# A change to a kernel

A Trainium2 kernel in Tile for eight cores. Each change is traced through the code before it is run; then its result is given, and at the end why.

## The inputs

From the reference program:

~~~python
kernel_name = 'mk_metaformer_d1_conv_nchw128_3f357b'
~~~

The reference program's inputs, by name, type and shape, before any split over the cores:

~~~text
x: bfloat16 [64, 128, 28, 28]
L0_conv_th_w: bfloat16 [32, 128]
L0_conv_th_s: bfloat16 [32]
L0_conv_th_b: bfloat16 [32]
L0_conv_ph_w: bfloat16 [32, 128]
L0_conv_ph_s: bfloat16 [32]
L0_conv_ph_b: bfloat16 [32]
L0_conv_ggs_w: bfloat16 [196, 1568]
L0_conv_ggs_s: bfloat16 [196]
L0_conv_ggs_b: bfloat16 [196]
L0_conv_gxs_w: bfloat16 [32, 128]
L0_conv_gxs_s: bfloat16 [32]
L0_conv_gxs_b: bfloat16 [32]
L0_conv_ws1_w: bfloat16 [49, 197]
L0_conv_ws1_s: bfloat16 [49]
L0_conv_ws1_b: bfloat16 [49]
L0_conv_ws2_w: bfloat16 [1, 49]
L0_conv_ws2_s: bfloat16 [1]
L0_conv_ws2_b: bfloat16 [1]
L0_conv_thc_w: bfloat16 [196, 784]
L0_conv_thc_s: bfloat16 [196]
L0_conv_thc_b: bfloat16 [196]
L0_conv_phc_w: bfloat16 [196, 784]
L0_conv_phc_s: bfloat16 [196]
L0_conv_phc_b: bfloat16 [196]
L0_conv_ggc_w: bfloat16 [32, 256]
L0_conv_ggc_s: bfloat16 [32]
L0_conv_ggc_b: bfloat16 [32]
L0_conv_gxc_w: bfloat16 [196, 784]
L0_conv_gxc_s: bfloat16 [196]
L0_conv_gxc_b: bfloat16 [196]
L0_conv_wc1_w: bfloat16 [8, 33]
L0_conv_wc1_s: bfloat16 [8]
L0_conv_wc1_b: bfloat16 [8]
L0_conv_wc2_w: bfloat16 [1, 8]
L0_conv_wc2_s: bfloat16 [1]
L0_conv_wc2_b: bfloat16 [1]
L0_ffn_router_w: bfloat16 [128, 8]
L0_ffn_router_b: bfloat16 [8]
L0_ffn_expert_w: bfloat16 [8, 128, 128]
L0_ffn_expert_b: bfloat16 [8, 128]
~~~

## The kernel

This version passes the check below.

~~~python
import numpy as np
import concourse.bass as bass
import concourse.tile as tile
from concourse import mybir
from concourse.libnrt import PhysicalAddress, get_dma_mask_from_physical, logical_to_physical_core_id
BF = mybir.dt.bfloat16
F32 = mybir.dt.float32
AF = mybir.ActivationFunctionType
ALU = mybir.AluOpType
AX = mybir.AxisListType
C = 128
S = 784
CH = 112
NJ = 7
HF = 392
NB = 8
GB = 4
NE = 8
MESH = ("core_a", "core_b", "hbm")
def input_shard_spec():
    return {"x": (MESH, None, None, None)}
def kernel(tc, ins, outs):
    nc = tc.nc
    from contextlib import ExitStack
    es = ExitStack()
    with es:
        _body(es, tc, nc, ins, outs[0])
class Clock:
    def __init__(self):
        self.free = {k: 0.0 for k in "TVAGS"}
        self.ready, self.seen = {}, {}
        self.last = 0.0
    def cost(self, eng, name, out, ins):
        n = 1
        for d in out.shape[1:]:
            n *= d
        if name == "dma_start":
            return (0.5 if eng == "G" else 0.4), 2.0
        if eng == "T":
            k = min(ins[0].shape[0], 128) if ins else 128
            share = 0.25 if k <= 32 or out.shape[0] <= 32 else 0.5 if out.shape[0] <= 64 and k > 64 else 1.0
            return max(0.06, n * 0.0006 * share), 0.25
        if eng == "A":
            return 0.13 + n * 0.00083, 0.2
        if eng == "G":
            return (0.2 + n * 0.00055, 0.2) if name == "partition_broadcast" else (0.1 + n * 0.002, 0.2)
        per = 0.00104
        if all(a.dtype == BF for a in [out, *ins]) and name == "tensor_tensor":
            per = 0.00054
        return 0.07 + n * per, 0.13
    def note(self, eng, name, args, kw):
        aps = [a for a in [*args, *kw.values()] if hasattr(a, "tensor") and hasattr(a, "shape")]
        if not aps:
            return
        out = kw.get("out", aps[0])
        ins = [a for a in aps if a is not out]
        t = self.free[eng]
        for a in aps:
            if name != "dma_start" or a is not out:
                t = max(t, self.ready.get(a.tensor.name, 0.0))
            if eng != "T" and name != "dma_start":
                t = max(t, self.seen.get(a.tensor.name, 0.0))
        dur, lat = self.cost(eng, name, out, ins)
        self.free[eng] = t + dur
        self.ready[out.tensor.name] = t + (0.0 if eng == "T" and name == "matmul" else dur + lat)
        if eng == "T":
            self.seen[out.tensor.name] = t + dur + lat
        else:
            self.seen.pop(out.tensor.name, None)
        self.last = max(self.last, t + dur + (0.0 if eng == "T" else lat))
class Engine:
    def __init__(self, eng, tag, clock):
        self._eng, self._tag, self._clock = eng, tag, clock
    def __getattr__(self, name):
        fn = getattr(self._eng, name)
        if not callable(fn):
            return fn
        def call(*args, **kw):
            res = fn(*args, **kw)
            self._clock.note(self._tag, name, args, kw)
            return res
        return call
class Plan:
    TIE = 0.4
    def __init__(self, clock):
        self.clock, self.todo, self.live, self.done = clock, {}, {}, {}
    def add(self, name, gen, after=(), on="T", rank=0, at=0.0):
        self.todo[name] = (gen, list(after), on, rank, at)
    def run(self, until=None):
        while True:
            for name, (gen, after, on, rank, at) in list(self.todo.items()):
                if all(k in self.done for k in after):
                    t = max([self.done[k] for k in after], default=at)
                    self.live[name] = [t, on, rank, gen() if callable(gen) else gen]
                    del self.todo[name]
            if until is not None and all(k in self.done for k in until):
                return
            if not self.live:
                return
            start = {k: max(v[0], self.clock.free[v[1]]) for k, v in self.live.items()}
            first = min(start.values())
            name = min((k for k in start if start[k] <= first + self.TIE), key=lambda k: (self.live[k][2], start[k]))
            cur = self.live[name]
            self.clock.last = 0.0
            try:
                next(cur[3])
                cur[0] = max(cur[0], self.clock.last)
            except StopIteration:
                self.done[name] = max(cur[0], self.clock.last)
                del self.live[name]
def _body(es, tc, nc, ins, out):
    W = {}
    for k, v in ins.items():
        W[k.replace("L0_conv_", "").replace("L0_ffn_", "")] = v
    def pool(name, bufs):
        return es.enter_context(tc.tile_pool(name=name, bufs=bufs))
    const = pool("const", 1)
    xp = pool("xp", 1)
    dram = es.enter_context(tc.tile_pool(name="dram", bufs=1, space=bass.MemoryType.DRAM))
    psum = es.enter_context(tc.tile_pool(name="psum", bufs=8, space=bass.MemoryType.PSUM))
    def ps32(shape):
        return psum.tile(shape, F32, tag="ps", name="ps")
    def ps16(shape):
        return psum.tile(shape, BF, tag="ps", name="psb")
    clock = Clock()
    V, A, G, T, SY = (
        Engine(e, k, clock) for e, k in ((nc.vector, "V"), (nc.scalar, "A"), (nc.gpsimd, "G"), (nc.tensor, "T"), (nc.sync, "S"))
    )
    ET = mybir.EngineType
    order = tc.manual_schedule(engines={ET.PE, ET.DVE, ET.Activation, ET.Pool})
    order.__enter__()
    smp = pool("smp", 2)
    xsp = pool("xsp", 1)
    xcp = pool("xcp", 8)
    tpp = pool("tpp", 2)
    ttp = pool("ttp", 2)
    ptp = pool("ptp", 1)
    yp = pool("yp", 4)
    hp = pool("hp", 2)
    x1p = pool("x1p", 2)
    sbp = pool("sbp", 1)
    raw_cm = tc.tile_pool(name="raw", bufs=1)
    raw = raw_cm.__enter__()
    idf = const.tile([C, C], F32, name="idf")
    G.memset(idf[:], 0.0)
    G.affine_select(out=idf[:], in_=idf[:], compare_op=ALU.not_equal, fill=1.0, base=0, pattern=[[-1, C]], channel_multiplier=1)
    vra = const.tile([12, 196], BF, name="vra")
    vrb = const.tile([8, 392], BF, name="vrb")
    V.memset(vra[:], 0.0)
    V.memset(vrb[:], 0.0)
    idb = const.tile([C, C], BF, name="idb")
    V.tensor_copy(idb[:], idf[:])
    cent = const.tile([C, C], BF, name="cent")
    V.tensor_scalar(cent[:], idf[:], 1.0 / C, None, ALU.subtract)
    mcol = const.tile([C, 1], BF, name="mcol")
    V.memset(mcol[:], 1.0 / C)
    centf = const.tile([C, C], F32, name="centf")
    V.tensor_scalar(centf[:], idf[:], 1.0 / C, None, ALU.subtract)
    I32 = mybir.dt.int32
    def rsqrt(dst, v, shape):
        h = smp.tile(shape, I32, name="rsq_h")
        w = smp.tile(shape, F32, name="rsq_w")
        V.tensor_scalar(h[:], v.bitcast(I32), 1, None, ALU.logical_shift_right)
        V.tensor_scalar(h[:], h[:], -1.0, float(0x5F1FFFF9), ALU.mult, ALU.add)
        y = h[:].bitcast(F32)
        for it, (k, c) in enumerate(((-0.703952253, 1.6819139087), (-0.5, 1.5))):
            V.tensor_tensor(w[:], y, y, ALU.mult)
            V.scalar_tensor_tensor(w[:], w[:], k, v, ALU.mult, ALU.mult)
            V.scalar_tensor_tensor(dst if it else y, w[:], c, y, ALU.add, ALU.mult)
    x_d = W["x"][:].rearrange("b c h w -> b c (h w)")
    xt = []
    for b in range(NB):
        xt.append(xp.tile([C, S], BF, name=f"x{b}"))
    for b in range(GB):
        (A if b % 2 else SY).dma_start(out=xt[b][:], in_=x_d[b])
    thw = raw.tile([96, C], BF, name="thw")
    A.dma_start(out=thw[0:32, :], in_=W["th_w"][:])
    A.dma_start(out=thw[32:64, :], in_=W["ph_w"][:])
    A.dma_start(out=thw[64:96, :], in_=W["gxs_w"][:])
    def row(eng, t, i, lo, name, slo=0, n=None):
        v = W[name][:]
        n = n or v.shape[0] - slo
        eng.dma_start(out=t[i : i + 1, lo : lo + n], in_=v[slo : slo + n].unsqueeze(0))
    ggw_a = raw.tile([100, 2 * S], BF, name="ggw_a")
    ggw_b = raw.tile([96, 2 * S], BF, name="ggw_b")
    ws1 = raw.tile([49, 197], BF, name="ws1")
    SY.dma_start(out=ggw_a[:], in_=W["ggs_w"][0:100, :])
    SY.dma_start(out=ggw_b[:], in_=W["ggs_w"][100:196, :])
    SY.dma_start(out=ws1[:], in_=W["ws1_w"][:])
    def rowk(eng, i, name, k, st):
        v = W[name][:]
        n = v.shape[0]
        eng.dma_start(
            out=vra[i : i + 1, 0 : k * st].rearrange("o (a q) -> o a q", a=k)[:, :, 0:n],
            in_=v.unsqueeze(0).unsqueeze(0).to_broadcast([1, k, n]),
        )
    for i, nm in enumerate(("th", "ph", "gxs")):
        rowk(G, 2 * i, nm + "_s", 4, 32)
        rowk(G, 2 * i + 1, nm + "_b", 4, 32)
    gsb = const.tile([C, 196], BF, name="gsb")
    G.dma_start(out=gsb[:], in_=W["ggs_s"][:].partition_broadcast(C))
    row(G, vra, 7, 0, "ggs_b")
    rowk(G, 8, "ws1_s", 2, 64)
    rowk(G, 9, "ws1_b", 2, 64)
    for q in range(2):
        G.dma_start(out=vra[10 + q : 11 + q, 64 * q : 64 * q + 49], in_=W["ws2_w"][:])
    sig4 = const.tile([C, 4], BF, name="sig4")
    for b in range(GB, NB):
        SY.dma_start(out=xt[b][:], in_=x_d[b])
    for i, nm in enumerate(("ws2_s", "ws2_b", "wc2_s", "wc2_b")):
        SY.dma_start(out=sig4[:, i : i + 1], in_=W[nm][:].partition_broadcast(C))
    wtn = raw.tile([C, 5, S], BF, name="wtn")
    SY.dma_start(out=wtn[:, 0, :], in_=W["thc_w"][0:128, :])
    SY.dma_start(out=wtn[:, 1, :], in_=W["phc_w"][0:128, :])
    SY.dma_start(out=wtn[0:68, 2, :], in_=W["thc_w"][128:196, :])
    SY.dma_start(out=wtn[68:128, 2, :], in_=W["gxc_w"][0:60, :])
    SY.dma_start(out=wtn[0:68, 3, :], in_=W["phc_w"][128:196, :])
    SY.dma_start(out=wtn[68:128, 3, :], in_=W["gxc_w"][60:120, :])
    SY.dma_start(out=wtn[0:76, 4, :], in_=W["gxc_w"][120:196, :])
    for k, sfx in ((0, "_s"), (1, "_b")):
        row(SY, vrb, k, 0, "thc" + sfx)
        row(SY, vrb, k, 196, "gxc" + sfx, 0, 60)
        row(SY, vrb, 2 + k, 0, "phc" + sfx)
        row(SY, vrb, 2 + k, 196, "gxc" + sfx, 60)
        row(SY, vrb, 4 + k, 0, "ggc" + sfx)
        row(SY, vrb, 4 + k, 128, "wc1" + sfx)
    SY.dma_start(out=vrb[6:7, 0:8], in_=W["wc2_w"][:])
    ggcw = raw.tile([32, 256], BF, name="ggcw")
    SY.dma_start(out=ggcw[:], in_=W["ggc_w"][:])
    wc1 = raw.tile([8, 33], BF, name="wc1")
    SY.dma_start(out=wc1[:], in_=W["wc1_w"][:])
    ew = raw.tile([C, NE, C], BF, name="ew")
    SY.dma_start(out=ew[:], in_=W["expert_w"][:].rearrange("e d c -> d e c"))
    rw = const.tile([C, NE], BF, name="rw")
    SY.dma_start(out=rw[:], in_=W["router_w"][:])
    rb = const.tile([CH, NE], BF, name="rb")
    SY.dma_start(out=rb[:], in_=W["router_b"][:].partition_broadcast(CH))
    bj = const.tile([CH, NJ, C], BF, name="bj")
    G.memset(bj[:], 0.0)
    gtp = const.tile([CH, 2, NJ, C], BF, name="gtp")
    G.memset(gtp[:], 0.0)
    for j in range(NJ):
        SY.dma_start(out=bj[56 + j : 112 : 7, j, :], in_=W["expert_b"][:])
    def transpose_to(dst, src, p, f, eng="v"):
        t = ps16([f, p])
        T.transpose(t[:], src, idb[0:p, 0:p])
        (V.tensor_copy if eng == "v" else A.copy)(dst, t[:])
    thT = const.tile([C, 96], BF, name="thT")
    va_c = const.tile([C, 12], F32, name="va_c")
    va_g = const.tile([96, 12], F32, name="va_g")
    vb_c = const.tile([C, 3, 8], F32, name="vb_c")
    late = {}
    def setup_mid():
        ggT = const.tile([CH, 2, NJ, 196], BF, name="ggT")
        late["ggT"] = ggT
        transpose_to(thT[:], thw[:], 96, C)
        for hf in range(2):
            for blk, (src, n, o0) in enumerate(((ggw_a, 100, 0), (ggw_b, 96, 100))):
                t = ps16([CH, NJ, 128])
                for j in range(NJ):
                    T.transpose(t[:, j, 0:n], src[:, hf * S + j * CH : hf * S + (j + 1) * CH], idb[0:n, 0:n])
                A.copy(ggT[:, hf, :, o0 : o0 + n], t[:, :, 0:n])
                yield 0.5
        t = ps16([C, 12])
        T.transpose(t[:], vra[:, 0:128], idb[0:12, 0:12])
        V.tensor_copy(va_c[:], t[:])
        t = ps16([96, 12])
        T.transpose(t[:], vra[:, 100:196], idb[0:12, 0:12])
        V.tensor_copy(va_g[:], t[:])
        w1a = const.tile([100, 64], BF, name="w1a")
        w1b = const.tile([96, 64], BF, name="w1b")
        w1g = const.tile([C, GB, 64], BF, name="w1g")
        G.memset(w1a[:], 0.0)
        G.memset(w1b[:], 0.0)
        G.memset(w1g[:], 0.0)
        transpose_to(w1a[:, 0:49], ws1[:, 1:101], 49, 100)
        transpose_to(w1b[:, 0:49], ws1[:, 101:197], 49, 96)
        wrep = const.tile([49, C], BF, name="wrep")
        V.tensor_copy(wrep[:], ws1[:, 0:1].to_broadcast([49, C]))
        t = ps32([C, 49])
        T.matmul(t[:], lhsT=wrep[:], rhs=idb[0:49, 0:49], start=True, stop=True)
        for b in range(GB):
            V.tensor_scalar(w1g[32 * b : 32 * b + 32, b, 0:49], t[32 * b : 32 * b + 32, :], 1.0 / 32, None, ALU.mult)
        sig_c = const.tile([C, 4], F32, name="sig_c")
        V.tensor_scalar(sig_c[:], sig4[:], 0.5, None, ALU.mult)
        ws2k = const.tile([C, 2], BF, name="ws2k")
        V.tensor_copy(ws2k[:], va_c[:, 10:12])
        wc2k = const.tile([8, 1], BF, name="wc2k")
        late.update(w1a=w1a, w1b=w1b, w1g=w1g, sig_c=sig_c, ws2k=ws2k, wc2k=wc2k)
        yield 0.2
    def setup_late():
        tpx = const.tile([CH, NJ, 5, 128], BF, name="tpx")
        late["tpx"] = tpx
        for blk in range(5):
            n = 76 if blk == 4 else 128
            t = ps16([CH, NJ, 128])
            for j in range(NJ):
                T.transpose(t[:, j, 0:n], wtn[0:n, blk, j * CH : (j + 1) * CH], idb[0:n, 0:n])
            (A.copy if blk % 2 else V.tensor_copy)(tpx[:, :, blk, 0:n], t[:, :, 0:n])
            yield 0.5
        t = ps16([C, 3, 8])
        for k in range(3):
            n = 128 if k < 2 else 76
            T.transpose(t[0:n, k, :], vrb[:, 128 * k : 128 * k + n], idb[0:8, 0:8])
            V.tensor_copy(vb_c[0:n, k, :], t[0:n, k, :])
        V.tensor_copy(late["wc2k"][:], vb_c[0:8, 0, 6:7])
        gcT = const.tile([C, 2, 32], BF, name="gcT")
        late["gcT"] = gcT
        for hf in range(2):
            transpose_to(gcT[:, hf, :], ggcw[:, hf * 128 : (hf + 1) * 128], 32, 128)
        c1T = const.tile([32, 8], BF, name="c1T")
        late["c1T"] = c1T
        transpose_to(c1T[:], wc1[:, 1:33], 8, 32)
        crep = const.tile([8, C], BF, name="crep")
        V.tensor_copy(crep[:], wc1[:, 0:1].to_broadcast([8, C]))
        t = ps32([C, 8])
        T.matmul(t[:], lhsT=crep[:], rhs=idb[0:8, 0:8], start=True, stop=True)
        c1m = const.tile([C, 8], BF, name="c1m")
        V.tensor_scalar(c1m[:], t[:], 1.0 / 196, None, ALU.mult)
        c1g = const.tile([C, 8], BF, name="c1g")
        idx = const.tile([C, 8], F32, name="idx")
        G.memset(idx[:], 1.0)
        G.affine_select(out=idx[:], in_=idx[:], compare_op=ALU.is_ge, fill=0.0, base=-68, pattern=[[0, 8]], channel_multiplier=1)
        V.tensor_tensor(c1g[:], c1m[:], idx[:], ALU.mult)
        late["c1m"], late["c1g"] = c1m, c1g
        ec = const.tile([C, NE, C], BF, name="ec")
        late["ec"] = ec
        for hf in range(2):
            t = ps32([C, 512])
            T.matmul(t[:], lhsT=cent[:], rhs=ew[:].rearrange("d e c -> d (e c)")[:, hf * 512 : (hf + 1) * 512], start=True, stop=True)
            A.copy(ec[:].rearrange("d e c -> d (e c)")[:, hf * 512 : (hf + 1) * 512], t[:])
        t = ps32([C, 8])
        T.matmul(t[:], lhsT=cent[:], rhs=rw[:], start=True, stop=True)
        wcf = const.tile([C, 8], F32, name="wcf")
        V.tensor_copy(wcf[:], t[:])
        late["wcf"] = wcf
        for g in range(2):
            rm = const.tile([C, GB, 35], BF, name=f"rm{g}")
            wcb = wcf[:].unsqueeze(1).to_broadcast([C, GB, 8])
            V.tensor_copy(rm[:, :, 3:11], wcb)
            V.tensor_tensor(rm[:, :, 19:27], wcb, rm[:, :, 3:11], ALU.subtract)
            late[f"rm{g}"] = rm
        rbf = const.tile([CH, 8], F32, name="rbf")
        V.tensor_copy(rbf[:], rb[:])
        late["rbf"] = rbf
        yield 0.6
    stt, xsq, x2 = {}, {}, {}
    rst, x1t, sigt, xcs, at = {}, {}, {}, {}, {}
    def squares(g, eng):
        for i in range(GB):
            b = g * GB + i
            xsq[b] = xsp.tile([C, S], BF, name=f"xsq{b}")
            if eng is A:
                A.activation(xsq[b][:], xt[b][:], AF.Square)
            else:
                eng.tensor_tensor(xsq[b][:], xt[b][:], xt[b][:], ALU.mult)
            yield 0.2
    def a_stats(g):
        st = smp.tile([CH, GB, NJ, 2], F32, name="st")
        rs = smp.tile([CH, GB, NJ], F32, name="rs")
        stt[g], rst[g] = st, rs
        sp = ps32([CH, GB, NJ, 2])
        for i in range(GB):
            b = g * GB + i
            for k, src in enumerate((xt[b], xsq[b])):
                for j in range(NJ):
                    T.matmul(sp[:, i, j, k : k + 1], lhsT=src[:, j * CH : (j + 1) * CH], rhs=mcol[:], start=True, stop=True)
                yield 0.5
        V.tensor_copy(st[:], sp[:])
        va = smp.tile([CH, GB * NJ], F32, name="va")
        st2 = st[:].rearrange("p b j k -> p (b j) k")
        V.tensor_tensor(va[:], st2[:, :, 0], st2[:, :, 0], ALU.mult)
        V.tensor_tensor(va[:], st2[:, :, 1], va[:], ALU.subtract)
        V.tensor_scalar(va[:], va[:], 0.0, 1e-6, ALU.max, ALU.add)
        yield 0.3
        rsqrt(rs[:].rearrange("p b j -> p (b j)"), va[:], [CH, GB * NJ])
        yield 1.0
    def a_ln(g):
        rs = rst[g]
        xcs[g] = []
        x1 = x1p.tile([CH, NJ, GB, C], BF, name="x1")
        x1t[g] = x1
        def norm(i):
            b = g * GB + i
            for lo, hi in ((0, 4), (4, 7)):
                tp = ps32([CH, hi - lo, C])
                for j in range(lo, hi):
                    T.matmul(tp[:, j - lo, :], lhsT=xt[b][:, j * CH : (j + 1) * CH], rhs=cent[:], start=True, stop=True)
                V.tensor_tensor(x1[:, lo:hi, i, :], tp[:], rs[:, i, lo:hi].unsqueeze(2).to_broadcast([CH, hi - lo, C]), ALU.mult)
        def back(i):
            cp = ps16([C, S])
            for j in range(NJ):
                T.transpose(cp[:, j * CH : (j + 1) * CH], x1[:, j, i, :], idb[0:CH, 0:CH])
            c_ = xcp.tile([C, S], BF, name="xc")
            A.copy(c_[:], cp[:])
            xcs[g].append(c_)
        norm(0)
        yield 0.6
        for i in range(1, GB):
            norm(i)
            yield 0.6
            back(i - 1)
            yield 0.5
        back(GB - 1)
        yield 0.5
    def a_gate(g):
        ggT, w1a, w1b, w1g, sig_c, ws2k = (late[k] for k in ("ggT", "w1a", "w1b", "w1g", "sig_c", "ws2k"))
        xc = xcs[g]
        pr, tt = [], []
        def toks(p):
            tp = ps16([CH, NJ, C])
            for j in range(NJ):
                T.transpose(tp[:, j, :], pr[p][:, j * CH : (j + 1) * CH], idb[:])
            s_ = ttp.tile([CH, NJ, C], BF, name=f"tt{p}")
            V.tensor_copy(s_[:], tp[:])
            tt.append(s_)
        for p in range(3):
            t_ = tpp.tile([C, S], BF, name=f"proj{p}")
            for hf in range(2):
                pp = ps32([C, HF])
                for i in range(GB):
                    T.matmul(pp[32 * i : 32 * i + 32, :], lhsT=thT[:, 32 * p : 32 * p + 32], rhs=xc[i][:, hf * HF : (hf + 1) * HF], start=True, stop=True)
                A.activation(t_[:, hf * HF : (hf + 1) * HF], pp[:], AF.Relu, bias=va_c[:, 2 * p + 1 : 2 * p + 2], scale=va_c[:, 2 * p : 2 * p + 1])
                yield 0.4
            pr.append(t_)
            if p:
                toks(p - 1)
                yield 0.5
        pp = ps32([C, 2, 196])
        for k in range(2):
            for j in range(NJ):
                T.matmul(pp[:, k, :], lhsT=tt[1 - k][:, j, :], rhs=ggT[:, k, j, :], start=(j == 0), stop=(j == NJ - 1))
            yield 0.7
        pt = ptp.tile([C, 2, 196], BF, name="pt")
        V.tensor_tensor(pt[:], pp[:], gsb[:].unsqueeze(1).to_broadcast([C, 2, 196]), ALU.mult)
        yield 0.3
        ya = [yp.tile([100, S], BF, name="ya") for _ in range(GB)]
        yb = [yp.tile([96, S], BF, name="yb") for _ in range(GB)]
        hh = [hp.tile([C, S], BF, name="h") for _ in range(2)]
        def half(hf, pair):
            sl = slice(hf * HF, (hf + 1) * HF)
            pp = ps32([C, HF])
            for k in range(3):
                for q in range(2):
                    i = 2 * pair + q
                    lhs, rhs = ((w1a[:], ya[i][:, sl]), (w1b[:], yb[i][:, sl]), (w1g[:, i, :], pr[2][:, sl]))[k]
                    T.matmul(pp[64 * q : 64 * q + 64, :], lhsT=lhs, rhs=rhs, start=(k == 0), stop=(k == 2))
            A.activation(hh[pair][:, sl], pp[:], AF.Relu, bias=va_c[:, 9:10], scale=va_c[:, 8:9])
        for hf in range(2):
            sl = slice(hf * HF, (hf + 1) * HF)
            for blk, (n, o0) in enumerate(((100, 0), (96, 100))):
                gps = [ps32([n, HF]) for _ in range(GB)]
                for k in range(2):
                    for i in range(GB):
                        T.matmul(gps[i][:], lhsT=pt[32 * i : 32 * i + 32, k, o0 : o0 + n], rhs=pr[k][32 * i : 32 * i + 32, sl], start=(k == 0), stop=(k == 1))
                for i in range(GB):
                    dst = (ya, yb)[blk][i]
                    bias = (va_c, va_g)[blk][0:n, 7:8]
                    if i % 2:
                        A.activation(dst[:, sl], gps[i][:], AF.Relu, bias=bias)
                    else:
                        V.tensor_scalar(dst[:, sl], gps[i][:], bias, 0.0, ALU.add, ALU.max)
                yield 1.1
                if hf and not blk:
                    for pair in range(2):
                        half(0, pair)
                        yield 0.6
        for pair in range(2):
            half(1, pair)
            yield 0.6
        sp = ps32([CH, 2, NJ, 2])
        for pair in range(2):
            for j in range(NJ):
                T.matmul(sp[:, pair, j, :], lhsT=hh[pair][:, j * CH : (j + 1) * CH], rhs=ws2k[:], start=True, stop=True)
            yield 0.5
        sg = smp.tile([CH, GB, NJ], F32, name="sg")
        sigt[g] = sg
        A.activation(sg[:].rearrange("p (a q) j -> p a j q", q=2), sp[:], AF.Tanh, bias=sig_c[0:CH, 1:2], scale=sig_c[0:CH, 0:1])
        V.tensor_scalar(sg[:], sg[:], 0.5, 0.5, ALU.mult, ALU.add)
        yield 0.3
        av = smp.tile([CH, GB, NJ], F32, name="av")
        at[g] = av
        x1 = x1t[g]
        for lo, hi in ((0, 4), (4, 7)):
            for i in range(GB):
                V.tensor_tensor(x1[:, lo:hi, i, :], x1[:, lo:hi, i, :], sg[:, i, lo:hi].unsqueeze(2).to_broadcast([CH, hi - lo, C]), ALU.mult)
                yield 0.5
        V.tensor_tensor(av[:], rst[g][:], sg[:], ALU.mult)
    gates, ctx = {}, {}
    def b_gate(g):
        tpx, gcT, c1T, c1m, c1g, sig_c = (late[k] for k in ("tpx", "gcT", "c1T", "c1m", "c1g", "sig_c"))
        x1 = x1t[g]
        vcb = lambda blk, k, n: vb_c[0:n, blk // 2, 2 * (blk % 2 if blk < 4 else 1) + k : 2 * (blk % 2 if blk < 4 else 1) + k + 1]
        sb = []
        for blk in range(5):
            n = 76 if blk == 4 else 128
            pp = ps32([n, GB * C])
            for j in range(NJ):
                T.matmul(pp[:], lhsT=tpx[:, j, blk, 0:n], rhs=x1[:, j].rearrange("p b c -> p (b c)"), start=(j == 0), stop=(j == NJ - 1))
                if j % 2:
                    yield 0.5
            s_ = sbp.tile([n, GB, C], BF, name=f"sb{blk}")
            A.activation(s_[:].rearrange("p b c -> p (b c)"), pp[:], AF.Relu, bias=vcb(blk, 1, n), scale=vcb(blk, 0, n))
            sb.append(s_)
            yield 0.4
        t1, p1, t2, p2, x3 = sb
        gc = []
        for k in range(2):
            (l1, l2), (r1, r2) = ((t1, t2), (p1, p2)) if k == 0 else ((p1, p2), (t1, t2))
            pp = ps32([C, GB, C])
            for i in range(GB):
                T.matmul(pp[:, i, :], lhsT=l1[:, i, :], rhs=r1[:, i, :], start=True, stop=False)
                T.matmul(pp[:, i, :], lhsT=l2[0:68, i, :], rhs=r2[0:68, i, :], start=False, stop=True)
            s_ = sbp.tile([C, GB * C], BF, name=f"gc{k}")
            (A.copy if k == 0 else V.tensor_copy)(s_[:], pp[:].rearrange("p b c -> p (b c)"))
            gc.append(s_)
            yield 0.6
        cps = []
        def tr(i):
            cp = ps16([C, S])
            for j in range(NJ):
                T.transpose(cp[:, j * CH : (j + 1) * CH], x1[:, j, i, :], idb[0:CH, 0:CH])
            cps.append(cp)
        fl = "p b c -> p (b c)"
        pw = ps32([8, GB * C])
        T.matmul(pw[:], lhsT=c1g[:], rhs=t2[:].rearrange(fl), start=True, stop=False)
        T.matmul(pw[:], lhsT=c1g[:], rhs=p2[:].rearrange(fl), start=False, stop=False)
        T.matmul(pw[:], lhsT=c1m[0:76, :], rhs=x3[:].rearrange(fl), start=False, stop=False)
        yield 0.8
        pp = ps32([32, GB * C])
        T.matmul(pp[:], lhsT=gcT[:, 0, :], rhs=gc[1][:], start=True, stop=False)
        T.matmul(pp[:], lhsT=gcT[:, 1, :], rhs=gc[0][:], start=False, stop=True)
        gj = sbp.tile([32, GB * C], BF, name="gj")
        A.activation(gj[:], pp[:], AF.Relu, bias=vb_c[0:32, 0, 5:6], scale=vb_c[0:32, 0, 4:5])
        yield 0.6
        tr(0)
        yield 0.4
        T.matmul(pw[:], lhsT=c1T[:], rhs=gj[:], start=False, stop=True)
        h2 = sbp.tile([8, GB * C], BF, name="h2")
        A.activation(h2[:], pw[:], AF.Relu, bias=vb_c[0:8, 1, 5:6], scale=vb_c[0:8, 1, 4:5])
        yield 0.4
        tr(1)
        yield 0.6
        pp = ps32([C, GB])
        for i in range(GB):
            T.matmul(pp[:, i : i + 1], lhsT=h2[:, i * C : (i + 1) * C], rhs=late["wc2k"][:], start=True, stop=True)
        gg = smp.tile([C, GB], F32, name="gg")
        A.activation(gg[:], pp[:], AF.Tanh, bias=sig_c[:, 3:4], scale=sig_c[:, 2:3])
        V.tensor_scalar(gg[:], gg[:], 0.5, 0.5, ALU.mult, ALU.add)
        yield 0.3
        rm = late[f"rm{g}"]
        rq = smp.tile([C, GB, 2], BF, name="rq")
        fr = smp.tile([C, GB, 10], F32, name="fr")
        V.tensor_tensor(fr[:, :, 2:10], late["wcf"][:].unsqueeze(1).to_broadcast([C, GB, 8]), gg[:].unsqueeze(2).to_broadcast([C, GB, 8]), ALU.mult)
        V.tensor_scalar(fr[:, :, 0], gg[:], 1.0 / C, None, ALU.mult)
        V.scalar_tensor_tensor(fr[:, :, 1], gg[:], 1.0 / C, gg[:], ALU.mult, ALU.mult)
        A.activation(rq[:, :, 0], fr[:, :, 0], AF.Copy, scale=2.0)
        A.activation(rm[:, :, 1], fr[:, :, 0], AF.Copy, scale=2.0)
        A.copy(rq[:, :, 1], fr[:, :, 1])
        cen = ps32([C, GB, 10])
        T.matmul(cen[:], lhsT=centf[:], rhs=fr[:], start=True, stop=True)
        yield 0.8
        V.tensor_copy(rm[:, :, 11:19], cen[:, :, 2:10])
        V.tensor_tensor(rm[:, :, 2], cen[:, :, 1], fr[:, :, 1], ALU.add)
        V.tensor_tensor(rm[:, :, 27:35], cen[:, :, 2:10], rm[:, :, 11:19], ALU.subtract)
        A.copy(rm[:, :, 0], cen[:, :, 0])
        q = smp.tile([CH, GB, NJ, 21], F32, name="q")
        yield
        for i in range(GB):
            b = g * GB + i
            qp = ps32([CH, NJ, 37])
            for j in range(NJ):
                sl = slice(j * CH, (j + 1) * CH)
                T.matmul(qp[:, j, 2:37], lhsT=xt[b][:, sl], rhs=rm[:, i, :], start=True, stop=True)
                T.matmul(qp[:, j, 0:2], lhsT=xsq[b][:, sl], rhs=rq[:, i, :], start=True, stop=True)
            A.copy(q[:, i], qp[:, :, 0:21])
            V.tensor_tensor(q[:, i, :, 5:21], q[:, i, :, 5:21], qp[:, :, 21:37], ALU.add)
            yield 1.1
        ctx[g] = (gg, q, cps, tr)
    def mix(g, i):
        b = g * GB + i
        gg, q, cps, tr = ctx[g]
        x2[b] = x2p.tile([C, S], BF, name="x2")
        V.scalar_tensor_tensor(x2[b][:], cps[i][:], gg[:, i : i + 1], xt[b][:], ALU.mult, ALU.add)
    def route(g):
        q = ctx[g][1]
        H = GB // 2
        a = at[g]
        m, ex2 = stt[g][:, :, :, 0], stt[g][:, :, :, 1]
        sh = [CH, GB, NJ]
        hs = range(2)
        bs = [slice(h * H, (h + 1) * H) for h in hs]
        sh8 = [CH, H, NJ, 8]
        def sm(name, s=sh):
            return smp.tile(s, F32, name=name)
        two = lambda name, s: [smp.tile(s, F32, name=name) for _ in hs]
        L, k1, l2 = two("L", sh8), two("k1", sh8), two("l2", sh8)
        mq, t1, mean2, e2 = sm("mq", [CH, GB, NJ, 2]), sm("t1"), sm("mean2"), sm("e2")
        b8 = lambda ap: ap.unsqueeze(3).to_broadcast(sh8)
        V.tensor_tensor(mq[:], q[:, :, :, 3:5], m.unsqueeze(3).to_broadcast([CH, GB, NJ, 2]), ALU.mult)
        V.tensor_tensor(t1[:], a[:], q[:, :, :, 2], ALU.mult)
        V.tensor_tensor(mq[:], q[:, :, :, 0:2], mq[:], ALU.subtract)
        V.tensor_tensor(mean2[:], t1[:], m, ALU.add)
        V.tensor_tensor(e2[:], a[:], mq[:, :, :, 1], ALU.mult)
        V.tensor_tensor(mean2[:], mean2[:], mean2[:], ALU.mult)
        V.tensor_tensor(e2[:], e2[:], mq[:, :, :, 0], ALU.add)
        V.tensor_tensor(mean2[:], ex2, mean2[:], ALU.subtract)
        V.tensor_tensor(e2[:], e2[:], a[:], ALU.mult)
        V.tensor_tensor(L[0][:], q[:, bs[0], :, 13:21], b8(a[:, bs[0]]), ALU.mult)
        V.tensor_tensor(e2[:], e2[:], mean2[:], ALU.add)
        V.tensor_tensor(L[1][:], q[:, bs[1], :, 13:21], b8(a[:, bs[1]]), ALU.mult)
        V.tensor_scalar(e2[:], e2[:], 0.0, 1e-5, ALU.max, ALU.add)
        yield
        for h in hs:
            V.tensor_tensor(L[h][:], L[h][:], q[:, bs[h], :, 5:13], ALU.add)
        r2 = sm("r2")
        rsqrt(r2[:].rearrange("p b j -> p (b j)"), e2[:].rearrange("p b j -> p (b j)"), [CH, GB * NJ])
        yield
        f8 = lambda t_: t_[:].rearrange("p b j e -> p (b j) e")
        f1 = lambda t_: t_[:].rearrange("p b j -> p (b j)")
        for h in hs:
            V.tensor_tensor(L[h][:], L[h][:], b8(r2[:, bs[h]]), ALU.mult)
        for h in hs:
            V.tensor_tensor(f8(L[h]), f8(L[h]), late["rbf"][:].unsqueeze(1).to_broadcast([CH, H * NJ, 8]), ALU.add)
        mx1, mx2, th = (two(nm, [CH, H, NJ]) for nm in ("mx1", "mx2", "th"))
        for h in hs:
            V.tensor_reduce(f1(mx1[h]), f8(L[h]), AX.X, ALU.max)
        yield
        for h in hs:
            V.tensor_tensor(k1[h][:], L[h][:], b8(mx1[h][:]), ALU.is_equal)
        for h in hs:
            V.scalar_tensor_tensor(l2[h][:], k1[h][:], -1e30, L[h][:], ALU.mult, ALU.add)
        yield
        for h in hs:
            V.tensor_reduce(f1(mx2[h]), f8(l2[h]), AX.X, ALU.max)
        for h in hs:
            V.tensor_tensor(mx1[h][:], mx2[h][:], mx1[h][:], ALU.subtract)
            A.activation(th[h][:], mx1[h][:], AF.Tanh, scale=0.5)
        yield
        for h in hs:
            V.tensor_tensor(L[h][:], L[h][:], b8(mx2[h][:]), ALU.is_ge)
        for h in hs:
            V.scalar_tensor_tensor(k1[h][:], k1[h][:], -2.0, L[h][:], ALU.mult, ALU.add)
        yield
        for h in hs:
            V.scalar_tensor_tensor(k1[h][:], k1[h][:], 0.5, b8(th[h][:]), ALU.mult, ALU.mult)
        for h in hs:
            V.scalar_tensor_tensor(l2[h][:], L[h][:], 0.5, k1[h][:], ALU.mult, ALU.add)
        for h in hs:
            gt = smp.tile([CH, H, 2, NE, NJ], BF, name="gt")
            gv = gt[:].rearrange("p b k e j -> p b k j e")
            A.copy(gv[:, :, 1], l2[h][:])
            V.tensor_tensor(gv[:, :, 0], l2[h][:], b8(r2[:, bs[h]]), ALU.mult)
            if g and not h:
                dst = gtp[:].rearrange("p s j (q r) -> p j s q r", r=32)[:, :, :, :, 0]
                V.tensor_tensor(
                    dst, l2[h][:, 0].rearrange("p j (s q) -> p j s q", s=2), r2[:, 0].unsqueeze(2).unsqueeze(3).to_broadcast([CH, NJ, 2, 4]), ALU.mult
                )
            for i in range(H):
                gates[g * GB + h * H + i] = gt[:, i]
        yield
    def mixes(g):
        tr = ctx[g][3]
        for i in range(GB):
            if i >= 2:
                tr(i)
            mix(g, i)
            yield
    def warm():
        w = smp.tile([C, 4], BF, name="warm")
        G.partition_broadcast(w[:], idb[0:1, 0:4])
        yield
    gTs, gbs = {}, {}
    def f_front(b):
        tp = ps16([CH, CH])
        T.transpose(tp[:], gates[b].rearrange("p k e j -> p (k e j)"), idb[0:CH, 0:CH])
        gT = smp.tile([CH, CH], BF, name="gT", bufs=4)
        A.copy(gT[:], tp[:])
        gTs[b] = gT
        if b == GB:
            for s_ in range(2):
                tq = ps16([C, S])
                for j in range(NJ):
                    T.transpose(tq[:, j * CH : (j + 1) * CH], gtp[:, s_, j, :], idb[0:CH, 0:CH])
                A.copy(gq[:, s_, :], tq[:])
        else:
            gr = gr4[32 * (b % 4) : 32 * (b % 4) + 1, :]
            G.dma_start(out=gr.rearrange("o (p t) -> o p t", t=CH), in_=gT[0:56, :])
        yield
    def f_spread(b):
        gb = gbp.tile([C, NE, S], BF, name="gb")
        if b == GB:
            for q in range(4):
                G.partition_broadcast(gb[:, 2 * q : 2 * q + 2].rearrange("p e s -> p (e s)"), gq[32 * q : 32 * q + 1].rearrange("o s t -> o (s t)"))
        else:
            G.partition_broadcast(gb[:].rearrange("p e s -> p (e s)"), gr4[32 * (b % 4) : 32 * (b % 4) + 1, :])
        gbs[b] = gb
        yield
    def f_mul(b):
        gb = gbs[b]
        for lo in range(0, NE, 2):
            V.tensor_tensor(gb[:, lo : lo + 2], gb[:, lo : lo + 2], x2[b][:].unsqueeze(1).to_broadcast([C, 2, S]), ALU.mult)
            yield
    def f_back(b):
        gb, gT = gbs[b], gTs[b]
        slot = (lambda e: e // 2 + 4 * (e % 2)) if b == GB else (lambda e: e)
        ec = late["ec"]
        ot = op.tile([C, S], BF, name="ot")
        pps = [ps32([C, HF]) for _ in range(2)]
        sls = [slice(hf * HF, (hf + 1) * HF) for hf in range(2)]
        for hf in range(2):
            T.matmul(pps[hf][:], lhsT=idb[:], rhs=x2[b][:, sls[hf]], start=True, stop=False)
            for j in range(NJ):
                lo, hi = max(j * CH, hf * HF), min((j + 1) * CH, (hf + 1) * HF)
                if lo < hi:
                    T.matmul(pps[hf][:, lo - hf * HF : hi - hf * HF], lhsT=bj[:, j, :], rhs=gT[:, lo - j * CH : hi - j * CH], start=False, stop=False)
            yield
        for e0 in (0, 4):
            for hf in range(2):
                for e in range(e0, e0 + 4):
                    T.matmul(pps[hf][:], lhsT=ec[:, slot(e), :], rhs=gb[:, e, sls[hf]], start=False, stop=(e == NE - 1))
                if e0:
                    A.copy(ot[:, sls[hf]], pps[hf][:])
                yield
        exchange(b, ot)
        yield
    def chain(*gens):
        for g_ in gens:
            yield from g_
    out_v = out[:].rearrange("(r i) c h w -> i r c (h w)", r=8)
    def peers(arm):
        lg = arm.logical
        first = lg - lg % 8
        phys = [logical_to_physical_core_id(first + r, arm.node_id_4, trn_type="TRN2") for r in range(8)]
        masks = [get_dma_mask_from_physical(p, phys[0]) for p in phys]
        return lg % 8, PhysicalAddress.from_phys(phys[0]), masks
    def exchange(b, ot):
        rv = rvs[b]
        for arm in tc.SwitchCoreId([mybir.EngineType.Pool, mybir.EngineType.SP], n=256):
            r, to, masks = peers(arm)
            if r == 0:
                cc.wait_entry_barrier(synchronizes=[rv[:]])
                nc.sync.dma_start(out=out_v[b, 0], in_=ot[:])
                cc.wait_inc(cc.sems[b], sum(bin(m).count("1") for m in masks[1:]), acquire=[rv[:]], expected_ns=3000)
                for lo, hi in ((1, 3), (3, 5), (5, 7), (7, 8)):
                    nc.sync.dma_start(out=out_v[b, lo:hi], in_=rv[lo:hi])
            else:
                cc.remote_dma(rv[r], ot[:], remote_sem=cc.sems[b], pid=to.pnc, routing_id=to.rid, dma_engine_mask=masks[r])
    rvs = [dram.tile([8, C, S], BF, name=f"rv{b}") for b in range(NB)]
    plan = Plan(clock)
    plan.add("st0", chain(squares(0, V), a_stats(0), a_ln(0)), rank=1)
    plan.add("mid", setup_mid(), rank=2, at=6.0)
    plan.add("sq1", squares(1, A), on="A", at=5.0)
    plan.add("ga0", lambda: a_gate(0), after=["st0", "mid"], rank=3)
    plan.add("late", setup_late(), after=["mid"], rank=4)
    plan.add("st1", lambda: chain(a_stats(1), a_ln(1)), after=["st0", "sq1"], rank=6)
    plan.run(until=["mid", "late"])
    raw_cm.__exit__(None, None, None)
    def pool2(name, bufs):
        return es.enter_context(tc.tile_pool(name=name, bufs=bufs, reuse_waits="tile"))
    gbp = pool2("gbp", 3)
    gr4 = gbp.tile([C, NE * S], BF, name="gr4", bufs=1)
    gq = gbp.tile([C, 2, S], BF, name="gq", bufs=1)
    x2p = pool2("x2p", 8)
    op = pool2("op", 3)
    with tc.collective(replica_groups=[list(range(8))], shared_outs=[rv[:] for rv in rvs], sems=NB) as cc:
        plan.add("wm", warm(), on="G")
        plan.add("ga1", lambda: a_gate(1), after=["st1", "ga0"], rank=7)
        for g in range(2):
            plan.add(f"b{g}", lambda g=g: b_gate(g), after=[f"ga{g}"] + (["b0"] if g else []), rank=(5, 8)[g])
            plan.add(f"m{g}", lambda g=g: mixes(g), after=[f"b{g}"], on="V", rank=(13, 14)[g])
            plan.add(f"r{g}", lambda g=g: route(g), after=[f"b{g}"], on="V", rank=5)
            for i in range(GB):
                b = g * GB + i
                ago = lambda k, n: [f"{k}{b - n}"] if b >= n else []
                plan.add(f"fr{b}", lambda b=b: f_front(b), after=[f"r{g}"] + ago("sp", 4) + ago("fr", 1), rank=6)
                plan.add(f"sp{b}", lambda b=b: f_spread(b), after=[f"fr{b | 1}"] + ago("sp", 1) + ago("bk", 3), on="G", rank=12)
                plan.add(f"mu{b}", lambda b=b: f_mul(b), after=[f"sp{b}", f"m{g}"] + ago("mu", 1), on="V", rank=15)
                plan.add(f"bk{b}", lambda b=b: f_back(b), after=[f"mu{b}"] + ago("bk", 1), rank=16)
        plan.run()
        order.__exit__(None, None, None)
~~~

## The check

Each version is built for the chip and then run in the instruction-level simulator with its race detector on. The run must end, and the outputs must be finite and agree with the reference within bounds. A version can fail by a data race, a semaphore race, a deadlock, NaN or inf, wrong values, a read of memory that it has not written, or a refusal by the build. The simulator fills memory that was never written with NaN and refuses most reads of bytes that still belong to an earlier tile. Tile gives a tile its slot at its first write; tiles of one tag take their slots in the order in which the code first writes them, while other ready work may be reordered; a deadlock over slots is found when the kernel is built.

## Change 1, to the kernel above

~~~diff
--- before.py
+++ after.py
@@ -15,6 +15,7 @@
 HF = 392
 NB = 8
 GB = 4
+UB = 2
 NE = 8
 MESH = ("core_a", "core_b", "hbm")
 def input_shard_spec():
@@ -138,7 +139,7 @@
     yp = pool("yp", 4)
     hp = pool("hp", 2)
     x1p = pool("x1p", 2)
-    sbp = pool("sbp", 1)
+    sbp = pool("sbp", 2)
     raw_cm = tc.tile_pool(name="raw", bufs=1)
     raw = raw_cm.__enter__()
     idf = const.tile([C, C], F32, name="idf")
@@ -158,8 +159,8 @@
     V.tensor_scalar(centf[:], idf[:], 1.0 / C, None, ALU.subtract)
     I32 = mybir.dt.int32
     def rsqrt(dst, v, shape):
-        h = smp.tile(shape, I32, name="rsq_h")
-        w = smp.tile(shape, F32, name="rsq_w")
+        h = smp.tile(shape, I32, name=f"rsq_h{shape[1]}")
+        w = smp.tile(shape, F32, name=f"rsq_w{shape[1]}")
         V.tensor_scalar(h[:], v.bitcast(I32), 1, None, ALU.logical_shift_right)
         V.tensor_scalar(h[:], h[:], -1.0, float(0x5F1FFFF9), ALU.mult, ALU.add)
         y = h[:].bitcast(F32)
@@ -487,19 +488,21 @@
                 yield 0.5
         V.tensor_tensor(av[:], rst[g][:], sg[:], ALU.mult)
     gates, ctx = {}, {}
-    def b_gate(g):
+    def b_gate(u):
         tpx, gcT, c1T, c1m, c1g, sig_c = (late[k] for k in ("tpx", "gcT", "c1T", "c1m", "c1g", "sig_c"))
-        x1 = x1t[g]
+        g, i0 = u // 2, UB * (u % 2)
+        us = slice(i0, i0 + UB)
+        x1 = x1t[g][:, :, us]
         vcb = lambda blk, k, n: vb_c[0:n, blk // 2, 2 * (blk % 2 if blk < 4 else 1) + k : 2 * (blk % 2 if blk < 4 else 1) + k + 1]
         sb = []
         for blk in range(5):
             n = 76 if blk == 4 else 128
-            pp = ps32([n, GB * C])
+            pp = ps32([n, UB * C])
             for j in range(NJ):
                 T.matmul(pp[:], lhsT=tpx[:, j, blk, 0:n], rhs=x1[:, j].rearrange("p b c -> p (b c)"), start=(j == 0), stop=(j == NJ - 1))
                 if j % 2:
                     yield 0.5
-            s_ = sbp.tile([n, GB, C], BF, name=f"sb{blk}")
+            s_ = sbp.tile([n, UB, C], BF, name=f"sb{blk}")
             A.activation(s_[:].rearrange("p b c -> p (b c)"), pp[:], AF.Relu, bias=vcb(blk, 1, n), scale=vcb(blk, 0, n))
             sb.append(s_)
             yield 0.4
@@ -507,67 +510,57 @@
         gc = []
         for k in range(2):
             (l1, l2), (r1, r2) = ((t1, t2), (p1, p2)) if k == 0 else ((p1, p2), (t1, t2))
-            pp = ps32([C, GB, C])
-            for i in range(GB):
+            pp = ps32([C, UB, C])
+            for i in range(UB):
                 T.matmul(pp[:, i, :], lhsT=l1[:, i, :], rhs=r1[:, i, :], start=True, stop=False)
                 T.matmul(pp[:, i, :], lhsT=l2[0:68, i, :], rhs=r2[0:68, i, :], start=False, stop=True)
-            s_ = sbp.tile([C, GB * C], BF, name=f"gc{k}")
+            s_ = sbp.tile([C, UB * C], BF, name=f"gc{k}")
             (A.copy if k == 0 else V.tensor_copy)(s_[:], pp[:].rearrange("p b c -> p (b c)"))
             gc.append(s_)
             yield 0.6
-        cps = []
-        def tr(i):
-            cp = ps16([C, S])
-            for j in range(NJ):
-                T.transpose(cp[:, j * CH : (j + 1) * CH], x1[:, j, i, :], idb[0:CH, 0:CH])
-            cps.append(cp)
         fl = "p b c -> p (b c)"
-        pw = ps32([8, GB * C])
+        pw = ps32([8, UB * C])
         T.matmul(pw[:], lhsT=c1g[:], rhs=t2[:].rearrange(fl), start=True, stop=False)
         T.matmul(pw[:], lhsT=c1g[:], rhs=p2[:].rearrange(fl), start=False, stop=False)
         T.matmul(pw[:], lhsT=c1m[0:76, :], rhs=x3[:].rearrange(fl), start=False, stop=False)
         yield 0.8
-        pp = ps32([32, GB * C])
+        pp = ps32([32, UB * C])
         T.matmul(pp[:], lhsT=gcT[:, 0, :], rhs=gc[1][:], start=True, stop=False)
         T.matmul(pp[:], lhsT=gcT[:, 1, :], rhs=gc[0][:], start=False, stop=True)
-        gj = sbp.tile([32, GB * C], BF, name="gj")
+        gj = sbp.tile([32, UB * C], BF, name="gj")
         A.activation(gj[:], pp[:], AF.Relu, bias=vb_c[0:32, 0, 5:6], scale=vb_c[0:32, 0, 4:5])
         yield 0.6
-        tr(0)
-        yield 0.4
         T.matmul(pw[:], lhsT=c1T[:], rhs=gj[:], start=False, stop=True)
-        h2 = sbp.tile([8, GB * C], BF, name="h2")
+        h2 = sbp.tile([8, UB * C], BF, name="h2")
         A.activation(h2[:], pw[:], AF.Relu, bias=vb_c[0:8, 1, 5:6], scale=vb_c[0:8, 1, 4:5])
         yield 0.4
-        tr(1)
-        yield 0.6
-        pp = ps32([C, GB])
-        for i in range(GB):
+        pp = ps32([C, UB])
+        for i in range(UB):
             T.matmul(pp[:, i : i + 1], lhsT=h2[:, i * C : (i + 1) * C], rhs=late["wc2k"][:], start=True, stop=True)
-        gg = smp.tile([C, GB], F32, name="gg")
+        gg = smp.tile([C, UB], F32, name="gg")
         A.activation(gg[:], pp[:], AF.Tanh, bias=sig_c[:, 3:4], scale=sig_c[:, 2:3])
         V.tensor_scalar(gg[:], gg[:], 0.5, 0.5, ALU.mult, ALU.add)
         yield 0.3
-        rm = late[f"rm{g}"]
-        rq = smp.tile([C, GB, 2], BF, name="rq")
-        fr = smp.tile([C, GB, 10], F32, name="fr")
-        V.tensor_tensor(fr[:, :, 2:10], late["wcf"][:].unsqueeze(1).to_broadcast([C, GB, 8]), gg[:].unsqueeze(2).to_broadcast([C, GB, 8]), ALU.mult)
+        rm = late[f"rm{g}"][:, us]
+        rq = smp.tile([C, UB, 2], BF, name="rq")
+        fr = smp.tile([C, UB, 10], F32, name="fr")
+        V.tensor_tensor(fr[:, :, 2:10], late["wcf"][:].unsqueeze(1).to_broadcast([C, UB, 8]), gg[:].unsqueeze(2).to_broadcast([C, UB, 8]), ALU.mult)
         V.tensor_scalar(fr[:, :, 0], gg[:], 1.0 / C, None, ALU.mult)
         V.scalar_tensor_tensor(fr[:, :, 1], gg[:], 1.0 / C, gg[:], ALU.mult, ALU.mult)
         A.activation(rq[:, :, 0], fr[:, :, 0], AF.Copy, scale=2.0)
         A.activation(rm[:, :, 1], fr[:, :, 0], AF.Copy, scale=2.0)
         A.copy(rq[:, :, 1], fr[:, :, 1])
-        cen = ps32([C, GB, 10])
+        cen = ps32([C, UB, 10])
         T.matmul(cen[:], lhsT=centf[:], rhs=fr[:], start=True, stop=True)
         yield 0.8
         V.tensor_copy(rm[:, :, 11:19], cen[:, :, 2:10])
         V.tensor_tensor(rm[:, :, 2], cen[:, :, 1], fr[:, :, 1], ALU.add)
         V.tensor_tensor(rm[:, :, 27:35], cen[:, :, 2:10], rm[:, :, 11:19], ALU.subtract)
         A.copy(rm[:, :, 0], cen[:, :, 0])
-        q = smp.tile([CH, GB, NJ, 21], F32, name="q")
-        yield
-        for i in range(GB):
-            b = g * GB + i
+        q = smp.tile([CH, UB, NJ, 21], F32, name="q")
+        yield
+        for i in range(UB):
+            b = UB * u + i
             qp = ps32([CH, NJ, 37])
             for j in range(NJ):
                 sl = slice(j * CH, (j + 1) * CH)
@@ -576,18 +569,15 @@
             A.copy(q[:, i], qp[:, :, 0:21])
             V.tensor_tensor(q[:, i, :, 5:21], q[:, i, :, 5:21], qp[:, :, 21:37], ALU.add)
             yield 1.1
-        ctx[g] = (gg, q, cps, tr)
-    def mix(g, i):
-        b = g * GB + i
-        gg, q, cps, tr = ctx[g]
-        x2[b] = x2p.tile([C, S], BF, name="x2")
-        V.scalar_tensor_tensor(x2[b][:], cps[i][:], gg[:, i : i + 1], xt[b][:], ALU.mult, ALU.add)
-    def route(g):
-        q = ctx[g][1]
-        H = GB // 2
-        a = at[g]
-        m, ex2 = stt[g][:, :, :, 0], stt[g][:, :, :, 1]
-        sh = [CH, GB, NJ]
+        ctx[u] = (gg, q, x1)
+    def route(u):
+        q = ctx[u][1]
+        H = UB // 2
+        g, i0 = u // 2, UB * (u % 2)
+        us = slice(i0, i0 + UB)
+        a = at[g][:, us]
+        m, ex2 = stt[g][:, us, :, 0], stt[g][:, us, :, 1]
+        sh = [CH, UB, NJ]
         hs = range(2)
         bs = [slice(h * H, (h + 1) * H) for h in hs]
         sh8 = [CH, H, NJ, 8]
@@ -595,17 +585,17 @@
             return smp.tile(s, F32, name=name)
         two = lambda name, s: [smp.tile(s, F32, name=name) for _ in hs]
         L, k1, l2 = two("L", sh8), two("k1", sh8), two("l2", sh8)
-        mq, t1, mean2, e2 = sm("mq", [CH, GB, NJ, 2]), sm("t1"), sm("mean2"), sm("e2")
+        mq, t1, mean2, e2 = sm("mq", [CH, UB, NJ, 2]), sm("t1"), sm("mean2"), sm("e2")
         b8 = lambda ap: ap.unsqueeze(3).to_broadcast(sh8)
-        V.tensor_tensor(mq[:], q[:, :, :, 3:5], m.unsqueeze(3).to_broadcast([CH, GB, NJ, 2]), ALU.mult)
-        V.tensor_tensor(t1[:], a[:], q[:, :, :, 2], ALU.mult)
+        V.tensor_tensor(mq[:], q[:, :, :, 3:5], m.unsqueeze(3).to_broadcast([CH, UB, NJ, 2]), ALU.mult)
+        V.tensor_tensor(t1[:], a, q[:, :, :, 2], ALU.mult)
         V.tensor_tensor(mq[:], q[:, :, :, 0:2], mq[:], ALU.subtract)
         V.tensor_tensor(mean2[:], t1[:], m, ALU.add)
-        V.tensor_tensor(e2[:], a[:], mq[:, :, :, 1], ALU.mult)
+        V.tensor_tensor(e2[:], a, mq[:, :, :, 1], ALU.mult)
         V.tensor_tensor(mean2[:], mean2[:], mean2[:], ALU.mult)
         V.tensor_tensor(e2[:], e2[:], mq[:, :, :, 0], ALU.add)
         V.tensor_tensor(mean2[:], ex2, mean2[:], ALU.subtract)
-        V.tensor_tensor(e2[:], e2[:], a[:], ALU.mult)
+        V.tensor_tensor(e2[:], e2[:], a, ALU.mult)
         V.tensor_tensor(L[0][:], q[:, bs[0], :, 13:21], b8(a[:, bs[0]]), ALU.mult)
         V.tensor_tensor(e2[:], e2[:], mean2[:], ALU.add)
         V.tensor_tensor(L[1][:], q[:, bs[1], :, 13:21], b8(a[:, bs[1]]), ALU.mult)
@@ -614,7 +604,7 @@
         for h in hs:
             V.tensor_tensor(L[h][:], L[h][:], q[:, bs[h], :, 5:13], ALU.add)
         r2 = sm("r2")
-        rsqrt(r2[:].rearrange("p b j -> p (b j)"), e2[:].rearrange("p b j -> p (b j)"), [CH, GB * NJ])
+        rsqrt(r2[:].rearrange("p b j -> p (b j)"), e2[:].rearrange("p b j -> p (b j)"), [CH, UB * NJ])
         yield
         f8 = lambda t_: t_[:].rearrange("p b j e -> p (b j) e")
         f1 = lambda t_: t_[:].rearrange("p b j -> p (b j)")
@@ -647,24 +637,27 @@
         for h in hs:
             V.scalar_tensor_tensor(l2[h][:], L[h][:], 0.5, k1[h][:], ALU.mult, ALU.add)
         for h in hs:
-            gt = smp.tile([CH, H, 2, NE, NJ], BF, name="gt")
+            gt = smp.tile([CH, H, 2, NE, NJ], BF, name="gt", bufs=4)
             gv = gt[:].rearrange("p b k e j -> p b k j e")
             A.copy(gv[:, :, 1], l2[h][:])
             V.tensor_tensor(gv[:, :, 0], l2[h][:], b8(r2[:, bs[h]]), ALU.mult)
-            if g and not h:
+            if u == 2 and not h:
                 dst = gtp[:].rearrange("p s j (q r) -> p j s q r", r=32)[:, :, :, :, 0]
                 V.tensor_tensor(
                     dst, l2[h][:, 0].rearrange("p j (s q) -> p j s q", s=2), r2[:, 0].unsqueeze(2).unsqueeze(3).to_broadcast([CH, NJ, 2, 4]), ALU.mult
                 )
             for i in range(H):
-                gates[g * GB + h * H + i] = gt[:, i]
-        yield
-    def mixes(g):
-        tr = ctx[g][3]
-        for i in range(GB):
-            if i >= 2:
-                tr(i)
-            mix(g, i)
+                gates[u * UB + h * H + i] = gt[:, i]
+        yield
+    def mixes(u):
+        gg, q, x1 = ctx[u]
+        for i in range(UB):
+            b = UB * u + i
+            cp = ps16([C, S])
+            for j in range(NJ):
+                T.transpose(cp[:, j * CH : (j + 1) * CH], x1[:, j, i, :], idb[0:CH, 0:CH])
+            x2[b] = x2p.tile([C, S], BF, name="x2")
+            V.scalar_tensor_tensor(x2[b][:], cp[:], gg[:, i : i + 1], xt[b][:], ALU.mult, ALU.add)
             yield
     def warm():
         w = smp.tile([C, 4], BF, name="warm")
@@ -766,16 +759,16 @@
     with tc.collective(replica_groups=[list(range(8))], shared_outs=[rv[:] for rv in rvs], sems=NB) as cc:
         plan.add("wm", warm(), on="G")
         plan.add("ga1", lambda: a_gate(1), after=["st1", "ga0"], rank=7)
-        for g in range(2):
-            plan.add(f"b{g}", lambda g=g: b_gate(g), after=[f"ga{g}"] + (["b0"] if g else []), rank=(5, 8)[g])
-            plan.add(f"m{g}", lambda g=g: mixes(g), after=[f"b{g}"], on="V", rank=(13, 14)[g])
-            plan.add(f"r{g}", lambda g=g: route(g), after=[f"b{g}"], on="V", rank=5)
-            for i in range(GB):
-                b = g * GB + i
-                ago = lambda k, n: [f"{k}{b - n}"] if b >= n else []
-                plan.add(f"fr{b}", lambda b=b: f_front(b), after=[f"r{g}"] + ago("sp", 4) + ago("fr", 1), rank=6)
-                plan.add(f"sp{b}", lambda b=b: f_spread(b), after=[f"fr{b | 1}"] + ago("sp", 1) + ago("bk", 3), on="G", rank=12)
-                plan.add(f"mu{b}", lambda b=b: f_mul(b), after=[f"sp{b}", f"m{g}"] + ago("mu", 1), on="V", rank=15)
-                plan.add(f"bk{b}", lambda b=b: f_back(b), after=[f"mu{b}"] + ago("bk", 1), rank=16)
+        for u in range(NB // UB):
+            ago = lambda k, n, u=u: [f"{k}{u - n}"] if u >= n else []
+            plan.add(f"b{u}", lambda u=u: b_gate(u), after=[f"ga{u // 2}"] + ago("b", 1) + ago("m", 2) + ago("r", 2), rank=(5, 5.5, 8, 8.5)[u])
+            plan.add(f"m{u}", lambda u=u: mixes(u), after=[f"b{u}"], on="V", rank=(13, 14)[u // 2])
+            plan.add(f"r{u}", lambda u=u: route(u), after=[f"b{u}"] + ago("r", 1), on="V", rank=5)
+        for b in range(NB):
+            ago = lambda k, n, b=b: [f"{k}{b - n}"] if b >= n else []
+            plan.add(f"fr{b}", lambda b=b: f_front(b), after=[f"r{b // UB}"] + ago("sp", 4) + ago("fr", 1), rank=6)
+            plan.add(f"sp{b}", lambda b=b: f_spread(b), after=[f"fr{b | 1}"] + ago("sp", 1) + ago("bk", 3), on="G", rank=12)
+            plan.add(f"mu{b}", lambda b=b: f_mul(b), after=[f"sp{b}", f"m{b // UB}"] + ago("mu", 1), on="V", rank=15)
+            plan.add(f"bk{b}", lambda b=b: f_back(b), after=[f"mu{b}"] + ago("bk", 1), rank=16)
         plan.run()
         order.__exit__(None, None, None)
~~~

### Trace

1. The diff, in order.
   - `UB = 2` is new, so four units `u` of two images replace two groups in the second half.
   - `sbp` goes from 1 to 2 buffers.
   - The `rsqrt` scratch tags become `rsq_h28`/`rsq_w28` and `rsq_h14`/`rsq_w14`.
   - `b_gate(u)` takes the slice `us` of `x1t[g]` and `rm{g}`. Its `sb*`, `gc*`, `gj`, `h2`, `gg`, `rq`, `fr`, `cen` and `q` shrink by half. `tr` and `cps` go.
   - `route(u)` slices `at[g]` and `stt[g]`, with `H = 1`. `gt` gets `bufs=4`, and the `gtp` write is guarded by `u == 2 and not h`.
   - `mixes(u)` makes its own PSUM transposes.
   - The plan gets `b0..b3`, `m0..m3`, `r0..r3` with new `after` lists. `fr` and `mu` refer to `b // UB`.

2. Indices. For u=0, g=0 and `us` is 0:2; for u=1, 2:4; for u=2, g=1 and 0:2; for u=3, 2:4. `b = UB * u + i` gives 0,1 / 2,3 / 4,5 / 6,7, which equals g*4 + i0 + i. `x1[:, j]` is [112, 2, 128], contiguous inside a 512-element row, so `"p b c -> p (b c)"` merges to 256 columns. It matches `ps32([n, UB * C])`, 1024 bytes in one 2 KiB bank. The reads of `x1`, `xt`, `xsq` and `rm[:, i, :]` name the same images.

3. Are all 35 columns of `rm` written for each unit before the `qp` matmul? Columns 3:11 and 19:27 come from `setup_late`, for all four images. Columns 0, 1, 2, 11:19 and 27:35 come from this unit through `us`. Together they cover 0 to 34. `rm0` for u=1 touches images 2:4 only, and Tile tracks any overlap, so no NaN column remains.

4. `route` shapes. `a` is [112,2,7], `m` and `ex2` [112,2,7], `mq` [112,2,7,2]. With H=1, `bs` is 0:1 and 1:2, `sh8` is [112,1,7,8], and `f8` gives [112,7,8], matching `[CH, H * NJ, 8]`. `rsqrt` gets [112,14]. `gates[u * UB + h * H + i]` runs 0,1 up to 6,7. For u=2, h=0 the `gtp` write takes `l2[0][:, 0]` and `r2[:, 0]`, which is image 4, and `f_front` uses `gtp` at `b == GB` = 4. The special case still meets its image. Vector instructions that read `cen`, `qp` or `cp` in PSUM each have one PSUM tensor input; the Trainium skill's PSUM page says a second would read as zeros.

5. Space. `sbp` had nine tiles of 1024 bytes in one buffer, 9216 bytes; now nine of 512 in two, 9216. `q` falls from 2352 to 1176 bytes per slot. `gt` is 448×2 before and 224×4 now. The extra `rsq` tags add about two hundred bytes. `smp` shrinks overall.

6. Slots with two buffers. Does unit 2 take a slot whose reader is not yet emitted? `gg` of u=0 is read by `mixes(0)` and `q` by `route(0)`; `b2` carries `ago("m", 2) + ago("r", 2)`, hence m0 and r0 precede it. `sb*`, `gc*`, `gj`, `h2`, `rq` and `fr` are read only inside `b_gate`, and `b2` follows `b1`. The route scratch (`L`, `k1`, `mx1` and so on) takes two tiles per call, and `ago("r", 1)` keeps calls apart. These close.

7. `gt`, four slots, two per unit. r2 reuses the tiles of r0, read by the transposes of fr0 and fr1. Nothing in `r2`'s list names `fr1`. fr0 needs r0 only and fr1 needs fr0 and r0; both are one step on T with rank 6. b2 also needs r0, is rank 8 on the same engine, and has many T steps before r2 can begin. At equal T time rank 6 is picked first, so fr0 and fr1 are emitted before b2 ends. For r3, the tiles are those of r1, read by fr2 and fr3; b3 waits for b2, r1 and m1 and has rank 8.5, so the same order holds.

8. `gT`, four buffers. fr4 reuses the slot of fr0, whose last reader is `bk0`, and fr4 waits only for r2, sp0 and fr3. Could the `A.copy` of fr4 be emitted before bk0's bias matmuls and close a cycle through V? r2 comes after b2, which needs ga1 and m0. mu0 needs only sp0 and m0, and sp0 needs fr1, on the otherwise idle G at about 3.6 µs. The `gT` reads are bk0's first two steps. The old plan put the same `fr4` edge against r1 of the whole group; now r0, m0 and sp0 are available after half of the first group, while b2 still waits for ga1. mu0 therefore has the length of ga1's tail and b2 to run. Rank 16 defers bk0 only within 0.4 of the earliest start, and the activation waits in b2 exceed that. Even a late bk0 would only stall ACT unless V also waits on a later ACT result. The exact clock is not computed by hand, so a small possibility remains.

9. PSUM, eight banks under one tag. Tiles open across a yield: one from `b_gate` (a block's `pp`, or `pw`, or `cen`), two from `f_back`, and inside one `a_gate` step four `gps`. That is seven at most, and `b` units never overlap because of `ago("b", 1)`. The removed `cps` had held two banks until `mixes`; now each `cp` is written by T and read by V in the same step. Is `pw` disturbed by another accumulation? Two live tiles never share a bank, so another group's `start=True` clears no bits of `pw`, by the zero region in the Trainium skill's PSUM page. Pressure drops.

10. First reads. `x2[b]` is assigned in `mixes(u)`, and `mu{b}` waits for `m{b // UB}`; `bk` follows `mu`. `gates[b]` exists since `fr{b}` waits for `r{b // UB}`. `sp{b}` waits for `fr{b | 1}`, the odd image of the same unit, so no cycle appears in the plan: sp0 needs fr1, fr4 needs sp0, sp4 needs fr5 and bk1. Every `ago` binds its variable as a default. `exchange` is still called in order 0..7 by the `bk` chain, with the same `cc.sems[b]` per image, so semaphores are unchanged.

11. Weighing. Indices, shapes, initial bytes and slot readers agree, and space does not grow. The riskiest new access is the first write of `gt` in `route(2)`; it closes on `after=[f"r{b // UB}"]` with `rank=6` for `fr`, ahead of b2's rank 8 or more. The residue is a slot deadlock over `gT` by unlucky ordering, which the lines make unlikely. The forecast is a pass.

Verdict before the run: it passes the check (chance of passing: 79 in 100).

### Result

The version deadlocked.

~~~text
concourse.bass_interp.DeadlockException: Deadlock detected!
Tile gT_2474 (needed by I-2475, InstTensorCopy from kernel.py::80) is waiting for a slot of tag 'gT' (without tag= or offset=, a tile's tag is its name) of pool 'smp' (bufs=4); all of that tag's slots are held by gT_1508, gT_1632, gT_1654, gT_2442.
If the tiles on a line above must be live at the same time, raise bufs= for their tag or give some of them another tag.
Core 0, ins I-2476, InstDMACopy from kernel.py::80 deadlocked waiting for instruction I-2475, InstTensorCopy from kernel.py::80 to complete in instruction I-2476
Core 0, ins I-2479, InstActivation from kernel.py::80 deadlocked waiting for instruction I-2475, InstTensorCopy from kernel.py::80 to start in instruction I-2479
Core 0, ins I-2488, InstTensorTensor from kernel.py::80 deadlocked waiting for instruction
~~~

## Trying a fix

Step 8 weighed this `gT` fault and dismissed it. The DMA I-2476 waiting on copy I-2475 excludes `fr4`; gT_2474 is likely `fr5`'s, and gT_1508 likely `fr1`'s, whose last reader is `bk1`. `after` omits `bk{b - 4}`. Eight live-range slots must suffice, one per image, without reordering the plan.

~~~diff
--- before.py
+++ after.py
@@ -668,5 +668,5 @@
         tp = ps16([CH, CH])
         T.transpose(tp[:], gates[b].rearrange("p k e j -> p (k e j)"), idb[0:CH, 0:CH])
-        gT = smp.tile([CH, CH], BF, name="gT", bufs=4)
+        gT = smp.tile([CH, CH], BF, name="gT", bufs=NB)
         A.copy(gT[:], tp[:])
         gTs[b] = gT
~~~

`f_front` makes eight `gT` tiles in all, so with `bufs=NB` none waits for a reader in `f_back`. Each takes 224 bytes per partition, so four more add 896, less than the 2352 that the two halved `q` slots free. The plan's order should stay as it was. The remaining risk is a later slot cycle hidden by this one, such as `gt` or PSUM; the readers of those are emitted earlier. Chance of passing: 85 in 100.

The patched version passed the check.

The run confirms that the `gT` slots were the fault and that nothing it hid fails the check; it was not run on a chip. Which image held which slot was inferred. The patch cures the fault without a new plan edge, for 896 bytes per partition. The forecast's "the readers of those are emitted earlier" holds for `gt` by rank only, since no `after` list orders `r2` behind `fr1`. Adding `ago("bk", 4)` to `fr` would order the readers instead; that was not run.

## Why change 1 failed

The deciding rule, from the message and the code: a slot frees only after its tile's readers have run, and `manual_schedule` fixes the order of T, V, ACT and Pool, so those readers must not stand behind work that waits for the new tile. No plan edge ensured this before the change either. The old `fr4` to `fr7` waited for the whole-group `r1`, and the order planned then passed with the same four slots.

On a chip. The build stops while the instructions are being ordered, so no program exists and nothing reaches a chip.

The trace in hindsight. Step 8 reached the right tag and the missing edge, then let it go. It tested only "fr4 reuses the slot of fr0" and bk0. The same reasoning one image on, fr5 against bk1, was not tried, although `fr5` needs only `r2`, `sp1` and `fr4`, while `bk1` needs `mu1`, which at rank 15 yields to route and gate work.

"Even a late bk0 would only stall ACT unless V also waits on a later ACT result" was left unchecked: `f_mul` has V read what ACT and Pool work leads up to, `route` has ACT and V exchange tiles, and `b_gate` has T and V read ACT's outputs. The claim that b2's activation waits exceed 0.4 was not computed either.

Step 11 repeated this as "which the lines make unlikely". A rank is a preference in `Plan.run`, not an edge; the `after` list of `fr` shows no `bk` name, and that was printed. Step 7's closing also rests on ranks, but the patched version keeps those four `gt` slots and passes. Step 11 says that the `gt` write closes on `after=[f"r{b // UB}"]`, but that entry orders `fr` behind its own `r`, not `r2` behind `fr1`; only the emitted order does that. Step 9's list of open PSUM tiles leaves out the `sp` of `a_stats` and `a_gate`'s own `pp` and `sp`, which also stay open across a yield; the patched version passes with the same eight banks.

To carry over. When a change splits units under a fixed emission order, list for each tag the readers of its earlier tiles, and check for every index that fewer than `bufs` of these tiles have a reader that waits for, or stands in its queue behind, work that needs the new tile. Plan edges from the steps with those readers assure it, and enough buffers make them unnecessary; an order that happens to be right also passes, but a rank or an estimated time does not guarantee one.
